# A change to a kernel

A Trainium2 kernel in raw Bass. Each change is traced through the code before it is run; then its result is given, and at the end why.

## The inputs

The reference program's inputs, by name, type and shape:

~~~text
x: float32 [4, 1024, 256]
cond_1024: float32 [4, 256]
ctx_1024: float32 [4, 77, 256]
L0_xcond_w_ada: float32 [256, 2304]
L0_xcond_b_ada: float32 [2304]
L0_xcond_w_qkv: float32 [256, 768]
L0_xcond_b_qkv: float32 [768]
L0_xcond_w_so: float32 [256, 256]
L0_xcond_b_so: float32 [256]
L0_xcond_w_q: float32 [256, 256]
L0_xcond_b_q: float32 [256]
L0_xcond_w_kv: float32 [256, 512]
L0_xcond_b_kv: float32 [512]
L0_xcond_w_co: float32 [256, 256]
L0_xcond_b_co: float32 [256]
L0_xcond_w_m1: float32 [256, 2048]
L0_xcond_b_m1: float32 [2048]
L0_xcond_w_m2: float32 [1024, 256]
L0_xcond_b_m2: float32 [256]
L1_xcond_Wq: float32 [256, 256]
L1_xcond_bq: float32 [256]
L1_xcond_Wkv: float32 [256, 512]
L1_xcond_bkv: float32 [512]
L1_xcond_Wp: float32 [256, 256]
L1_xcond_bp: float32 [256]
L1_xcond_Wss_q: float32 [256, 512]
L1_xcond_bss_q: float32 [512]
L1_xcond_Wss_kv: float32 [256, 512]
L1_xcond_bss_kv: float32 [512]
~~~

## The kernel

This version passes the check below. Parts that the changes do not touch are left out, as marked.

~~~python
from contextlib import ExitStack
import numpy as np
import concourse.bass as bass
from concourse import mybir
F32 = mybir.dt.float32
ALU = mybir.AluOpType
ACT = mybir.ActivationFunctionType
AX = mybir.AxisListType
BATCH, LEN, CH, HEADS, LC = 4, 1024, 256, 16, 77
P = 128
HD = CH // HEADS
KC = CH // P
HH = HEADS // KC
# ... lines 14 to 17 left out
PAIRS = HEADS * LC
HALF_PAIRS = HH * LC
HCH = -(-HALF_PAIRS // P)
NCH = KC * HCH
HALF_COLS = HCH * P
FULL = (HCH - 1) * P
TAIL = HALF_PAIRS - FULL
def chunk_heads(n):
    c, lo = n // HCH, n % HCH * P
    return [HH * c + i for i in range(lo // LC, min(lo + P - 1, HALF_PAIRS - 1) // LC + 1)]
H0 = [P * c // LC for c in range(NCH)]
NHM = max(min(P * c + P - 1, PAIRS - 1) // LC - H0[c] + 1 for c in range(NCH))
HP = HEADS // 2
QUAD = 32
ROWS = P // QUAD
LCP = 80
UNITS = 4
HU = HEADS // UNITS
CHUNK_PAIRS = [sorted({h // 2 for h in chunk_heads(n)}) for n in range(NCH)]
# ... lines 37 to 42 stand in the diff
COLS = [("mod_scale", 10), ("mod_shift", 10), ("bq_a", 2), ("bk_a", 2), ("bv_a", 2), ("bq_b", 2), ("bk_b", 2),
        ("bv_b", 2), ("bq_d", 2), ("bk_d", 2), ("bv_d", 2), ("bm1_a", HJ), ("bm1_b", HJ)]
# ... lines 45 to 48 left out
BANK = {
    "A.k": 6, "A.q": 5, "A.v": 7, "A.mT": 6, "A.PV": 5, "A.Y": 5, "B.th": 6, "B.q": 6, "B.PT0": 7, "B.PT1": 5,
    "B.PT2": 6, "B.PV": 4, "B.Y": 6, "C.th": 4, "C.up0": 7, "C.up1": 4, "C.up2": 5, "C.up3": 7, "C.up4": 4,
    "C.up5": 7, "C.up6": 6, "C.up7": 4, "C.dn0": 7, "D.th": 4, "D.q": 6, "D.PT0": 6, "D.PT1": 5, "D.PT2": 4,
    "D.PV": 7, "D.Y": 5, "A.th": 4,
# ... lines 54 to 60 stand in the diff
G_COPIES = 2
def block_kernel(nc, a, out):
    ctx = ExitStack()
    with ctx:
        def sb(name, shape, dt=F32, stack=ctx):
            return stack.enter_context(nc.sbuf_tensor(name, shape, dt))
        def sem(name):
            return ctx.enter_context(nc.semaphore(name))
        ps = ctx.enter_context(nc.psum_tensor("ps", [P, 8, 512], F32))
        wide = ps[:, 0:ROWS, :]
# ... lines 71 to 77 stand in the diff
        w_q = sb("w_q_sb", [P, KC, CH])
        w_qd = sb("w_qd_sb", [P, KC, CH])
        w_pd = sb("w_pd_sb", [P, KC, CH])
        cols = sb("cols_sb", [P, NCOLS])
        ident = sb("ident_sb", [P, P])
# ... lines 83 to 87 left out
        gate_mlp = sb("gate_mlp", [P, BATCH, CH])
        gate_b = sb("gate_b", [P, 3, BATCH, CH])
# ... lines 90 to 96 stand in the diff
        X, XN, XG, HT, ST, MV, VE, RS, NM = ({} for _ in range(9))
        QT, PR, PT, OT, DS, RC = ({} for _ in range(6))
# ... lines 99 to 108 left out
        def attention_work(s):
            QT[s] = sb(f"qT_{s}", [P, KC, P])
            OT[s] = sb(f"oT_{s}", [P, KC, P])
            RC[s] = sb(f"rc_{s}", [P, HEADS, 1])
# ... lines 113 to 117 left out
        va = sb("v_A", [P, HEADS, QUAD])
        MXA = sb("mx_A", [P, ROWS, 2, HD])
        PT["A"] = sb("pT_A", [P, ROWS, 4 * P])
        EV = sb("ev_A", [P, HEADS, QUAD])
        O = sb("o_A", [P, HEADS, HD])
        work("B")
        attention_work("B")
        MXB = sb("mx_B", [P, HEADS, TOPK])
        T16 = sb("top_B", [P, HEADS, TOPK])
        DS["B"] = sb("sum_B", [P, HEADS, 1])
        S = {"B": sb("scores_B", [P, HEADS, LC])}
        PR["B"] = sb("p_B", [P, NCH * P])
        DS["D"] = sb("sum_D", [P, HEADS, 1])
        MXD = sb("mx_D", [P, HEADS, 1])
        with ExitStack() as early:
            w_mod = sb("w_mod_sb", [P, KC, 20 * P], F32, early)
            w_gate = sb("w_gate_sb", [P, KC, 3 * CH], F32, early)
# ... lines 135 to 137 left out
        FOLD = [None, sb("fold2_D", [P, HEADS, LCP // 4])]
        with ExitStack() as early:
            condT = sb("condT_sb", [P, KC, BATCH], F32, early)
            scT = sb("scT", [P, KC, BATCH], F32, early)
# ... lines 142 to 169 stand in the diff
        work("C")
        SA = sb("silu_C", [P, HJ, P])
# ... lines 172 to 174 left out
        S["D"] = sb("scores_D", [P, HEADS, LCP])
        PR["D"] = sb("p_D", [P, NCH * P])
        PT["D"] = sb("pT_D", [P, NCH, P])
        FOLD[0] = sb("fold_D", [P, HEADS, LCP // 2])
        Y = sb("y_D", [P, CH])
        ld = {n: sem(f"ld_{n}") for n in ("cond", "small", "mod_a", "mod", "gate", "rows", "qkv", "so",
                                          "b", "kv_b", "kv_d", "up", "down", "d", "ctx")}
        silu_done, zeroed, masks_ok, rows_ok = (sem(n) for n in (
            "silu_done", "zeroed", "masks_ok", "rows_ok"))
        kbias_ok = sem("kbias_ok")
        mod_ps, mod_done, gate_ps, gate_done, gb_done, wo_done, tables_out = (sem(n) for n in (
            "mod_ps", "mod_done", "gate_ps", "gate_done", "gb_done", "wo_done", "tables_out"))
# ... lines 187 to 195 stand in the diff
        def numbered(name, n):
            return [sem(f"{name}_{k}") for k in range(n)]
# ... lines 198 to 202 left out
        k_ps, kb_ok, v_ps, v_ok = (sem(n) for n in ("k_ps", "kb_ok", "v_ps", "v_ok"))
        mxa_ok, mt_ps, qa_ok, st_ps, pa_ok, ev_ok, rca_ok, o_ok = (sem(n) for n in (
            "mxa_ok", "mt_ps", "qa_ok", "st_ps", "pa_ok", "ev_ok", "rca_ok", "o_ok"))
        sc_ok, sm_ok, e_ok, n_ok, pt_ps, pt_ok, rc_ok = (
            per_stage(n, "BD") for n in ("sc_ok", "sm_ok", "e_ok", "n_ok", "pt_ps", "pt_ok", "rc_ok"))
        top_ok = numbered("top_ok", UNITS)
        sum_last, rc_last, n_last = (sem(n) for n in ("sum_last", "rc_last", "n_last"))
        keep_ok, t16_ok, e16_ok, mxd_ok, fold_ok = (sem(n) for n in ("keep_ok", "t16_ok", "e16_ok", "mxd_ok", "fold_ok"))
        u_ps, sa_ok, g_ok = sem("u_ps"), sem("sa_ok"), sem("g_ok")
        xb_ok, xb_out, xt_in = sem("xb_ok"), sem("xb_out"), sem("xt_in")
        tmp_ok, yd_ok, y_out = sem("tmp_ok"), sem("yd_ok"), sem("y_out")
# ... lines 214 to 218 left out
        def batch(t):
            return t // TPB
        def mod_col(table, idx, t):
            return table[:, idx, batch(t):batch(t) + 1]
        def quad(g):
            return slice(QUAD * g, QUAD * (g + 1))
# ... lines 225 to 231 left out
        def first(t):
            return t == 0
# ... lines 234 to 246 left out
        def late_bank(t, name):
            return ps[:, place(t, name), :]
        block = ctx.enter_context(nc.Block())
        @block.sync
        def _(sp):
            def load_weights(dst, src, s):
                sp.dma_start(dst, src).then_inc(ld[s], 16)
            x_rows = a["x"].rearrange("b l c -> (b l) c")
            out_rows = out.rearrange("b l c -> (b l) c")
            def load_x(t):
                if t >= X_COPIES:
                    sp.wait_ge(xn_ok["A"], t + 1 - X_COPIES)
                    sp.wait_ge(xg_ok["A"], t + 1 - X_COPIES)
                for lo, hi, row in parts(t):
                    sp.dma_start(X["A"][lo:hi, t % X_COPIES, :], x_rows[row:row + hi - lo]).then_inc(x_load[t % X_COPIES], 16)
            def store_y(t):
# ... lines 263 to 285 stand in the diff
                load_weights(w_kv["D"][:], a["Wkv"], "kv_d")
            def move_input(t):
                sp.wait_ge(xb_ok, t)
                for i in range(ROWS):
                    sp.dma_start(turned[t % 2, :, :, :, i, :].rearrange("j k c q -> k c j q"),
                                 XB[quad(i), :].rearrange("k (c j q) -> k c j q", c=KC, j=ROWS)).then_inc(xb_out, 16)
                sp.wait_ge(xb_out, 16 * ROWS * t)
                sp.dma_start(XN["A"][:], turned[t % 2].rearrange("j k c i q -> (j k) (c i q)")).then_inc(xt_in, 16)
            def write_tables():
                sp.wait_ge(gate_done, 1)
                sp.dma_start(tables[0, 0:3].rearrange("n b c -> b n c"), gate_rows[:]).then_inc(tables_out, 16)
                sp.wait_ge(gb_done, 2)
                sp.dma_start(tables[0, 3:6].rearrange("n b c -> b n c"), bias_rows[:, 0:3, :]).then_inc(tables_out, 16)
                sp.dma_start(tables[0, 6, 0:1], bias_rows[0:1, 3, :]).then_inc(tables_out, 16)
            def spread(dst, n, s):
                src = tables[:, n].partition_broadcast(P).rearrange("p a b c -> p (a b) c")
                sp.dma_start(dst, src).then_inc(table_in[s], 16)
            def read_tables(s):
                if s == 0:
                    sp.wait_ge(tables_out, 16 * 3)
                spread(gate_mlp[:] if s == 2 else gate[:, s], s, s)
                spread(gate_b[:, s], 3 + s, s)
                if s == 2:
                    src = tables[:, 6, 0:1].partition_broadcast(P).rearrange("p a b c -> p (a b c)")
                    sp.dma_start(bp_row[:], src).then_inc(table_in[s], 16)
            def load_mlp_weights(n):
                if n == 0:
                    sp.wait_ge(mod_done, 5)
                    sp.wait_ge(gate_done, 1)
# ... lines 315 to 321 left out
            def fill():
                write_tables()
                read_tables(0)
# ... lines 325 to 338 stand in the diff
                load_next_x(6)
                load_mlp_weights(1)
# ... lines 341 to 377 left out
            load_weights(w_kv["B"][:], a["w_kv"], "kv_b")
            load_weights(ctxn[:], a["ctxn"], "ctx")
            load_weights(vmask[:], a["vmask"], "ctx")
# ... lines 381 to 386 left out
            sp.wait_ge(y_out, stored(TILES - 1))
        @block.gpsimd
        def _(pool):
            g = nc.gpsimd
            selfs = [0]
            def link(ins):
                selfs[0] += 1
                ins.then_inc(pool_self, 1)
                pool.wait_ge(pool_self, selfs[0])
            g.memset(half_neg[:], -0.5).then_inc(zeroed, 1)
            g.memset(neg_one[:], -1.0).then_inc(zeroed, 1)
            g.memset(eps[:, 0:1], EPS0).then_inc(zeroed, 1)
# ... lines 399 to 407 stand in the diff
            def set_up_masks():
                pool.wait_ge(ld["small"], 16 * 3)
                g.tensor_tensor(mask2[:], mask4[:, 0:2], mask4[:, 2:4], ALU.add).then_inc(masks_ok, 1)
                pool.wait_ge(masks_ok, 1)
            def set_up_keys(s):
                pool.wait_ge(ck_done[s], 1)
                for c in range(KC):
                    ins = g.tensor_tensor(KB[s][:, c], kT[s][:, c].unsqueeze(2).to_broadcast([P, BATCH, 2, LC]),
                                          mask2[:].unsqueeze(1).unsqueeze(3).to_broadcast([P, BATCH, 2, LC]), ALU.mult)
                ins.then_inc(kb_done[s], 1)
            def set_up_context_rstd():
# ... lines 419 to 446 stand in the diff
                    pool.wait_ge(xn_ok[s], t)
                g.tensor_tensor(VE[s][:, 0:1], MV[s][:, 1:2], eps[:, LN[s] // 3:LN[s] // 3 + 1], ALU.add).then_inc(rstd[s], 1)
                g.tensor_tensor(VE[s][:, 1:2], MV[s][:, 0:1], neg_one[:], ALU.mult).then_inc(rstd[s], 1)
# ... lines 450 to 452 left out
                g.tensor_tensor(NM[s][:], VE[s][:, 1:2], RS[s][:], ALU.mult).then_inc(rstd[s], 1)
            def add_bias(t, s):
# ... lines 455 to 458 left out
                if t >= X_COPIES:
                    if s == "C":
                        pool.wait_ge(x_in["D"], t + 1 - X_COPIES)
                    elif s == "D":
                        pool.wait_ge(yd_ok, t + 1 - X_COPIES)
                    else:
                        pool.wait_ge(x_in[NEXT[s]], t + 1 - X_COPIES)
# ... lines 466 to 473 stand in the diff
                pool.wait_ge(rca_ok, t + 1)
                if not first(t):
                    pool.wait_ge(ot_ok["A"], t)
                g.tensor_tensor(O[:], EV[:, :, 0:HD], RC["A"][:].to_broadcast([P, HEADS, HD]), ALU.mult).then_inc(o_ok, 1)
            def less_max(t, s, c):
                heads = half_heads(c)
                if s == "B":
# ... lines 481 to 484 left out
                    where = half_pairs("B", c).rearrange("p (h k) -> p h k", h=HH)
                    g.tensor_tensor(where, S["B"][:, heads, :], MXB[:, heads, 0:1].to_broadcast([P, HH, LC]),
                                    ALU.subtract).then_inc(sm_ok["B"], 1)
                else:
                    pool.wait_ge(mxd_ok, KC * t + c + 1)
                    where = S["D"][:, heads, 0:LC]
                    g.tensor_tensor(where, where, MXD[:, heads, :].to_broadcast([P, HH, LC]),
                                    ALU.subtract).then_inc(sm_ok["D"], 1)
            def top_less_max(t):
# ... lines 494 to 497 left out
                g.tensor_tensor(T16[:], MXB[:], MXB[:, :, 0:1].to_broadcast([P, HEADS, TOPK]), ALU.subtract).then_inc(t16_ok, 1)
            def fold_sums(t):
# ... lines 500 to 502 left out
                n = LCP // 2
                g.tensor_tensor(FOLD[0][:], S["D"][:, :, 0:n], S["D"][:, :, n:2 * n], ALU.add).then_inc(fold_ok, 1)
                n = LCP // 4
                pool.wait_ge(fold_ok, 2 * t + 1)
                g.tensor_tensor(FOLD[1][:], FOLD[0][:, :, 0:n], FOLD[0][:, :, n:2 * n], ALU.add).then_inc(fold_ok, 1)
            def normalise_weights(t, s, c):
# ... lines 509 to 512 left out
                rc = RC[s][:, half_heads(c), :].to_broadcast([P, HH, LC])
                where = half_pairs(s, c).rearrange("p (h k) -> p h k", h=HH)
                if s == "B":
                    pool.wait_ge(keep_ok, KC * t + c + 1)
                    src = where
                else:
# ... lines 519 to 521 left out
                    src = S["D"][:, half_heads(c), 0:LC]
                g.tensor_tensor(where, src, rc, ALU.mult).then_inc(n_ok[s], 1)
# ... lines 524 to 529 stand in the diff
                g.tensor_tensor(X["D"][:, t % X_COPIES, :], XG["C"][:, t % X_COPIES, :], TMP[:], ALU.add).then_inc(x_in["D"], 1)
            def fill():
                reciprocal_root(0, "A")
                set_up_masks()
# ... lines 534 to 546 stand in the diff
                top_less_max(0)
                less_max(0, "B", 1)
                reciprocal_root(1, "B")
                normalise_weights(0, "B", 0)
                add_bias(2, "A")
                add_bias(3, "A")
# ... lines 553 to 559 stand in the diff
                divide_a(2)
                top_less_max(1)
# ... lines 562 to 719 left out
        def _(act):
            sc = nc.scalar
            def set_up_keys(s):
                act.wait_ge(ck_ps[s], 1)
# ... lines 724 to 726 left out
                ins.then_inc(ck_done[s], 1)
            def set_up_values(s):
                act.wait_ge(cv_ps[s], 1)
                sc.copy(vn[s][:].rearrange("k (m n) c -> k m (n c)", m=2), pair_banks[0:LC]).then_inc(cv_done[s], 1)
            def set_up_context():
                act.wait_ge(ct_ps, 1)
# ... lines 733 to 746 left out
            def modulate(t, s):
                by_transfer = s == "A" and not first(t)
                if by_transfer:
                    act.wait_ge(xt_in, 16 * t)
                else:
# ... lines 752 to 757 stand in the diff
                                        scale=mod_col(scaleT, 2 * LN[s] + c, t), bias=mod_col(shiftT, 2 * LN[s] + c, t))
                ins.then_inc(h_ok[s], 1)
            def queries(t, s):
# ... lines 761 to 765 left out
                for c in range(KC):
                    ins = sc.activation(QT[s][:, c, :], late_bank(t, f"{s}.q")[:, c * P:(c + 1) * P], ACT.Identity, bias=col(BQ[s], c))
                ins.then_inc(q_ok[s], 1)
            def key_blocks(t):
                act.wait_ge(k_ps, t + 1)
                if first(t):
                    act.wait_ge(kbias_ok, KBIAS)
# ... lines 773 to 780 left out
            def values(t):
                act.wait_ge(v_ps, t + 1)
                if first(t):
                    act.wait_ge(zeroed, ZEROED)
                else:
                    act.wait_ge(pv_ps["A"], t)
                sc.copy(va[:, :, 0:HD], bank("A.v")[:, 0:CH].rearrange("p (h d) -> p h d", h=HEADS)).then_inc(v_ok, 1)
# ... lines 788 to 792 left out
            def output_t(t, s):
# ... lines 794 to 796 left out
                sc.copy(OT[s][:].rearrange("p c q -> p (c q)"), late_bank(t, f"{s}.PV")[:, 0:KC * P]).then_inc(ot_ok[s], 1)
            def copy_scores(t, s, c):
                act.wait_ge(s_ps[s], t + 1)
                if s == "B":
                    if not first(t):
                        for u in (2 * c, 2 * c + 1):
                            act.wait_ge(top_ok[u], 4 * t - 2)
                        act.wait_ge(sm_ok["B"], KC * t + c - 1)
# ... lines 805 to 811 stand in the diff
                sc.copy(where.rearrange("p (g j) k -> p g j k", g=ROWS),
                        wide[:, :, c * 2 * LC:(c + 1) * 2 * LC].rearrange("p g (j k) -> p g j k", j=2)).then_inc(sc_ok[s], 1)
            def exponentials(t, s, c):
                act.wait_ge(sm_ok[s], KC * t + c + 1)
                where = half_pairs("B", c) if s == "B" else S["D"][:, half_heads(c), 0:LC]
                sc.activation(where, where, ACT.Exp, scale=SCALE).then_inc(e_ok[s], 1)
            def top_exponentials(t):
                act.wait_ge(t16_ok, t + 1)
# ... lines 820 to 828 stand in the diff
                sc.copy(PT[s][:, lo:hi, :].rearrange("p c q -> p (c q)"),
                        late_bank(t, f"{s}.PT{k}")[:, 0:(hi - lo) * P]).then_inc(pt_ok[s], 1)
# ... lines 831 to 835 left out
            def fill():
# ... lines 837 to 845 left out
                set_up_values("B")
# ... lines 847 to 1201 left out
            act.wait_ge(ld["cond"], 16)
# ... lines 1203 to 1208 left out
        def _(dve):
            v = nc.vector
            def set_up_rows():
                dve.wait_ge(ld["small"], 16 * 3)
                v.tensor_reduce(sel[:], ident[:].rearrange("p (g r) -> p r g", g=ROWS), AX.X, ALU.add).then_inc(rows_ok, 1)
            def set_up_key_bias():
                dve.wait_ge(masks_ok, 1)
                dve.wait_ge(rows_ok, 1)
                for c in range(KC):
                    for j in range(2):
                        row = j * HD + c
                        v.scalar_tensor_tensor(out=kb_bias[:, c, j:j + 1], in0=mask2[:, 1 - j:2 - j], scalar=col("bk_a", c),
                                               in1=sel[:, row:row + 1], op0=ALU.mult, op1=ALU.subtract).then_inc(kbias_ok, 1)
            def set_up_context_statistics():
                dve.wait_ge(ld["ctx"], 16 * 3)
                for b in range(BATCH):
                    v.bn_stats(cst[:, b, :], ctxn[:, b, :]).then_inc(cstat, 1)
# ... lines 1226 to 1228 left out
            def set_up_context():
                dve.wait_ge(crstd, 1)
                for b in range(BATCH):
                    ins = v.tensor_scalar(ctxn[:, b, :], ctxn[:, b, :], cmv[:, b, 0:1], crs[:, b:b + 1],
                                          ALU.subtract, ALU.mult)
                ins.then_inc(cnorm, 1)
            def set_up_modulation(ln):
                dve.wait_ge(mod_ps, ln + 1)
                if ln == 0:
                    dve.wait_ge(ld["small"], 16 * 3)
                mod = ps[:, ln % 2, 0:16].rearrange("p (m i b) -> p m i b", m=2, b=BATCH)
                for m, (table, name) in enumerate(((scaleT, "mod_scale"), (shiftT, "mod_shift"))):
                    ins = v.scalar_tensor_tensor(
                        out=table[:, 2 * ln:2 * ln + 2, :], in0=mod[:, m], scalar=1.0 - m,
                        in1=cols[:, COL[name] + 2 * ln:COL[name] + 2 * ln + 2].unsqueeze(2).to_broadcast([P, KC, BATCH]),
                        op0=ALU.add, op1=ALU.add)
                ins.then_inc(mod_done, 1)
            def set_up_gate():
                dve.wait_ge(gate_ps, 1)
                dve.wait_ge(ld["rows"], 16)
# ... lines 1249 to 1254 stand in the diff
                w = (w_so, w_co)[n]
                for k in range(KC):
                    ins = v.tensor_tensor(w_out["AB"[n]][:, k], w[:, k].unsqueeze(1).to_broadcast([P, BATCH, CH]),
                                          gate[:, n], ALU.mult)
                ins.then_inc(wo_done, 1)
            def spread_value_bias():
                dve.wait_ge(ld["small"], 16 * 3)
                for n, name in enumerate(("bv_a", "bv_b", "bv_d")):
                    ins = v.tensor_copy(bv_rep[:, n], cols[:, COL[name]:COL[name] + KC].unsqueeze(2).to_broadcast([P, KC, BATCH]))
                ins.then_inc(bv_ok, 1)
            def set_up_bias():
                dve.wait_ge(bias_ps, 1)
                dve.wait_ge(ld["rows"], 16)
                v.tensor_tensor(bias_rows[:, 0:2, :].rearrange("b n c -> b (n c)"), ps[0:BATCH, 0, :],
                                rows[:, 3:5, :].rearrange("b n c -> b (n c)"), ALU.add).then_inc(bias_done, 1)
                v.tensor_tensor(bias_rows[:, 3, :], ps[0:BATCH, 1, 0:CH], rows[:, 6, :], ALU.add).then_inc(bias_done, 1)
                dve.wait_ge(gate_done, 1)
                dve.wait_ge(bias_done, 2)
                v.tensor_tensor(bias_rows[:, 0:2, :], gate_rows[:, 0:2, :], bias_rows[:, 0:2, :], ALU.mult).then_inc(gb_done, 1)
                v.tensor_tensor(bias_rows[:, 2, :], gate_rows[:, 2, :], rows[:, 5, :], ALU.mult).then_inc(gb_done, 1)
# ... lines 1275 to 1289 left out
            def maxima_a(t, c):
                dve.wait_ge(s_ps["A"], t + 1)
                if first(t):
                    dve.wait_ge(zeroed, ZEROED)
# ... lines 1294 to 1307 left out
            def turn_outputs(t):
# ... lines 1309 to 1311 left out
                v.transpose(EV[:].rearrange("p n r -> p (n r)"), bank("A.PV")).then_inc(ev_ok, 1)
                dve.wait_ge(ev_ok, t + 1)
                v.reciprocal(RC["A"][:], EV[:, :, HD:HD + 1]).then_inc(rca_ok, 1)
# ... lines 1315 to 1319 left out
            def select(t, u, step):
# ... lines 1321 to 1330 left out
                if first(t) and step == 1:
                    dve.wait_ge(mod_ps, 5)
# ... lines 1333 to 1339 stand in the diff
                    elif step == 1:
                        ins = v.match_replace(R[:, h, :], MXB[:, h, 0:8], S["B"][:, h, :], LOW)
                    elif step == 2:
# ... lines 1343 to 1346 left out
            def keep_chosen(t, c):
# ... lines 1348 to 1351 left out
                v.scalar_tensor_tensor(out=w, in0=R[:, half_heads(c), :].rearrange("p h k -> p (h k)"), scalar=LOW,
                                       in1=w, op0=ALU.is_equal, op1=ALU.mult).then_inc(keep_ok, 1)
            def half_sums(t, c):
                dve.wait_ge(e_ok["D"], KC * t + c + 1)
                return v.tensor_reduce(DS["D"][:, half_heads(c), 0], S["D"][:, half_heads(c), 0:LC], AX.X, ALU.add)
# ... lines 1357 to 1361 left out
            def normalise_second_half(t):
                dve.wait_ge(rc_last, KC)
                dve.wait_ge(pt_ps["D"], 3 * t)
                v.tensor_tensor(half_pairs("D", 1).rearrange("p (h k) -> p h k", h=HH), S["D"][:, half_heads(1), 0:LC],
                                RC["D"][:, half_heads(1), :].to_broadcast([P, HH, LC]), ALU.mult).then_inc(n_last, 1)
# ... lines 1367 to 1392 left out
            def less_max_from_psum(t, c):
                dve.wait_ge(mxd_ok, KC * t + c + 1)
                dve.wait_ge(n_ok["D"], KC * t + c - 1)
                most = MXD[:, half_heads(c), :].rearrange("p (g j) k -> p g j k", g=ROWS).to_broadcast([P, ROWS, 2, LC])
                v.tensor_tensor(S["D"][:, half_heads(c), 0:LC].rearrange("p (g j) k -> p g j k", g=ROWS),
                                scores_in_psum(c), most, ALU.subtract).then_inc(sm_ok["D"], 1)
            def maxima_d(t, c):
# ... lines 1400 to 1402 left out
                v.tensor_reduce(MXD[:, half_heads(c), 0], S["D"][:, half_heads(c), 0:LC], AX.X, ALU.max).then_inc(mxd_ok, 1)
            def residual(t, s):
                dve.wait_ge(y_ps[s], t + 1)
                dve.wait_ge(xg_ok[s], t + 1)
                y = late_bank(t, f"{s}.Y")[:, 0:CH]
# ... lines 1408 to 1412 left out
                nxt = NEXT[s]
                if t >= X_COPIES:
# ... lines 1415 to 1424 stand in the diff
                                       in1=SA[:, j, :], op0=ALU.add, op1=ALU.mult).then_inc(g_ok, 1)
            def gated(t):
# ... lines 1427 to 1431 left out
                v.tensor_tensor(TMP[:], bank("C.dn0")[:, 0:CH], gate_mlp[:, batch(t), :], ALU.mult).then_inc(tmp_ok, 1)
            def fill():
# ... lines 1434 to 1447 left out
                statistics(2, "A")
                turn_back(0)
# ... lines 1450 to 1455 stand in the diff
                set_up_modulation(4)
                statistics(3, "A")
# ... lines 1458 to 1469 left out
                select(0, 2, 2)
                turn_outputs(1)
                select(0, 2, 3)
                select(0, 3, 1)
                select(0, 3, 2)
# ... lines 1475 to 1480 stand in the diff
                keep_chosen(0, 0)
                residual(1, "A")
# ... lines 1483 to 1847 left out
            dve.wait_ge(zeroed, ZEROED)
# ... lines 1849 to 1854 left out
        def _(pe):
            mm = nc.tensor.matmul
            WIDE = 0
            held = dict.fromkeys((WIDE, 4, 5, 6, 7))
            def claim(n, until):
                if held[n]:
                    pe.wait_ge(*held[n])
                held[n] = until
            def set_up_modulation(ln):
                if ln == 0:
                    pe.wait_ge(silu_done, 1)
                    pe.wait_ge(ld["mod_a"], 16)
                elif ln == 1:
                    pe.wait_ge(ld["mod"], 32)
# ... lines 1869 to 1874 left out
            def set_up_gates():
                pe.wait_ge(silu_done, 1)
                pe.wait_ge(ld["gate"], 16)
# ... lines 1878 to 1882 left out
            def set_up_keys(s):
                if s == "B":
                    pe.wait_ge(ld["ctx"], 16 * 3)
                    pe.wait_ge(ld["kv_b"], 16)
                else:
                    pe.wait_ge(kv_hT, 1)
                    pe.wait_ge(ld["kv_d"], 16)
                claim(WIDE, (ck_done[s], 1))
                src = ctxT if s == "B" else kvT
                for c in range(KC):
                    for k in range(KC):
                        ins = mm(pair_banks[:, c, 0:BATCH * LC], w_kv[s][:, k, c * P:(c + 1) * P],
                                 src[:, k].rearrange("p b k -> p (b k)"), start=(k == 0), stop=(k == KC - 1))
                ins.then_inc(ck_ps[s], 1)
            def set_up_values(s):
                if s == "B":
                    pe.wait_ge(ld["ctx"], 16 * 3)
                    pe.wait_ge(ld["kv_b"], 16)
                else:
                    pe.wait_ge(kv_hT, 1)
                    pe.wait_ge(ld["kv_d"], 16)
                claim(WIDE, (cv_done[s], 1))
                src = ctxT if s == "B" else kvT
                for b in range(BATCH):
                    for k in range(KC):
# ... lines 1908 to 1913 stand in the diff
                for c in range(KC):
                    for b in range(BATCH):
                        ins = nc.tensor.transpose(pair_banks[:, c, b * LC:(b + 1) * LC], ctxn[:, b, c * P:(c + 1) * P],
                                                  ident[0:LC, 0:LC])
                ins.then_inc(ct_ps, 1)
            def set_up_bias():
                pe.wait_ge(bv_ok, 1)
                pe.wait_ge(ld["so"], 16 * 3)
                claim(WIDE, (bias_done, 2))
                for n, w in enumerate((w_so, w_co, w_pd)):
                    for k in range(KC):
                        ins = mm(ps[0:BATCH, n // 2, n % 2 * CH:(n % 2 + 1) * CH], bv_rep[:, n, k, :], w[:, k, :],
                                 start=(k == 0), stop=(k == KC - 1))
                ins.then_inc(bias_ps, 1)
            def transpose_h(t, s):
                pe.wait_ge(xn_ok[s], t + 1)
                if first(t) and s == "A":
                    pe.wait_ge(ld["small"], 16 * 3)
                claim(place(t, f"{s}.th"), (h_ok[s], t + 1))
                for c in range(KC):
                    ins = nc.tensor.transpose(late_bank(t, f"{s}.th")[:, c * P:(c + 1) * P], XN[s][:, c * P:(c + 1) * P], ident[:])
                ins.then_inc(h_ps[s], 1)
            def project_q(t, s):
                pe.wait_ge(h_ok[s], t + 1)
                if first(t):
                    pe.wait_ge(ld[{"A": "qkv", "B": "b", "D": "d"}[s]], 16)
# ... lines 1940 to 1946 left out
            def project_k(t):
                pe.wait_ge(h_ok["A"], t + 1)
                if first(t):
                    pe.wait_ge(ld["qkv"], 16)
# ... lines 1951 to 1956 left out
            def project_v(t):
                pe.wait_ge(h_ok["A"], t + 1)
                if first(t):
                    pe.wait_ge(ld["qkv"], 16)
# ... lines 1961 to 1974 left out
            def transpose_max(t):
                pe.wait_ge(mxa_ok, KC * t + KC)
                claim(BANK["A.mT"], (qa_ok, t + 1))
                nc.tensor.transpose(bank("A.mT")[:, 0:P], MXA[:].rearrange("p g j r -> p (g j r)"), ident[:]).then_inc(mt_ps, 1)
# ... lines 1979 to 1989 left out
            def weigh_values_a(t):
# ... lines 1991 to 1994 left out
                for c in range(KC):
                    for m in range(2):
                        at = (2 * c + 1 - m) * P
                        for q in range(ROWS):
                            ins = mm(blocks[quad(q), c, m], va[:, HH * c + 2 * q + m, :],
                                     PT["A"][:, q, at:at + P].rearrange("p (b i) -> p b i", b=ROWS), start=True, stop=True)
                ins.then_inc(pv_ps["A"], 1)
            def scores(t, s):
                pe.wait_ge(q_ok[s], t + 1)
                if first(t):
                    pe.wait_ge(kb_done[s], 1)
                claim(WIDE, (sc_ok[s], KC * t + KC))
                for c in range(KC):
                    for g in range(ROWS):
                        ins = mm(wide[:, g, c * 2 * LC:(c + 1) * 2 * LC], QT[s][quad(g), c, :],
                                 KB[s][quad(g), c, batch(t)].rearrange("p j k -> p (j k)"), start=True, stop=True)
                ins.then_inc(s_ps[s], 1)
            def transpose_p(t, s, k):
# ... lines 2013 to 2018 left out
                claim(place(t, f"{s}.PT{k}"), (pt_ok[s], 3 * t + k + 1))
                lo, hi = PT_CHUNKS[k]
                for n in range(lo, hi):
# ... lines 2022 to 2027 stand in the diff
                    pe.wait_ge(vb_done[s], 1)
                claim(place(t, f"{s}.PV"), (ot_ok[s], t + 1))
                for c in range(KC):
# ... lines 2031 to 2037 stand in the diff
                pe.wait_ge(ot_ok[s], t + 1)
                if first(t) and s != "D":
                    pe.wait_ge(wo_done, 1 + LN[s])
                claim(place(t, f"{s}.Y"), (yd_ok if s == "D" else x_in[NEXT[s]], t + 1))
                for k in range(KC):
                    w = w_pd[:, k, :] if s == "D" else w_out[s][:, k, batch(t), :]
                    ins = mm(late_bank(t, f"{s}.Y")[:, 0:CH], OT[s][:, k, :], w, start=(k == 0), stop=(k == KC - 1))
                ins.then_inc(y_ps[s], 1)
            def up(t, j):
                pe.wait_ge(h_ok["C"], t + 1)
                if first(t):
                    pe.wait_ge(ld["up"], 16 * KC)
                claim(BANK[f"C.up{j}"], (g_ok, HJ * t + j + 1))
                for half in range(2):
                    for k in range(KC):
                        m = half * HID + j * P
                        ins = mm(bank(f"C.up{j}")[:, half * P:(half + 1) * P], w_m1[:, k, m:m + P],
                                 HT["C"][:, t % HT_COPIES["C"], k, :], start=(k == 0), stop=(k == KC - 1))
                ins.then_inc(u_ps, 1)
            def down(t, half):
                if half == 0:
                    claim(BANK["C.dn0"], (tmp_ok, t + 1))
                    if first(t):
                        pe.wait_ge(ld["down"], 16)
                pe.wait_ge(g_ok, HJ * t + (half + 1) * HJ // 2)
                for j in range(half * HJ // 2, (half + 1) * HJ // 2):
                    ins = mm(bank("C.dn0")[:, 0:CH], G[:, t % G_COPIES, j, :], w_m2[:, j, :], start=(j == 0), stop=(j == HJ - 1))
                if half == 1:
                    ins.then_inc(y_ps["C"], 1)
            def fill():
# ... lines 2068 to 2080 left out
                set_up_values("B")
                set_up_modulation(2)
                project_v(1)
# ... lines 2084 to 2089 stand in the diff
                project_q(0, "B")
                set_up_modulation(4)
# ... lines 2092 to 2095 left out
                weigh_values_a(1)
                project_k(2)
# ... lines 2098 to 2103 stand in the diff
                project_v(2)
                project_q(1, "B")
# ... lines 2106 to 2403 left out
def _laid_out(i):
# ... lines 2405 to 2412 left out
    flat = np.concatenate([bada[1], bada[4], bada[7], bq[0], bk[0], bada[0], bada[3], bada[6], bq[1], bk[1],
# ... lines 2414 to 2445 left out
~~~

## The check

Each version is built for the chip and then run in the instruction-level simulator with its race detector on. The run must end, and the outputs must be finite and agree with the reference within bounds. A version can fail by a data race, a semaphore race, a deadlock, NaN or inf, wrong values, a read of memory that it has not written, or a refusal by the build. The simulator fills memory that was never written with NaN and refuses most reads of bytes that still belong to an earlier tile.

## Change 1, to the kernel above

~~~diff
--- before.py
+++ after.py
@@ -37,6 +37,9 @@
 PAIR_CHUNKS = [[(n, CHUNK_PAIRS[n].index(p)) for n in range(NCH) if p in CHUNK_PAIRS[n]] for p in range(HP)]
 PT_CHUNKS = [(0, 4), (4, 8), (8, NCH)]
 PT_HALVES = [0, 1, 1]
+CHUNK_WIDTH = [2 * HD * len(CHUNK_PAIRS[m]) for m in range(HCH)]
+VALUE_BANK = [3, 0, 1, 2, 3]
+VALUE_COL = [0, 0, 0, 0, KC * BATCH * CHUNK_WIDTH[0]]
 SCALE = 1.0 / float(HD) ** 0.5
 LOW = -3.0e38
 EPS0, EPS1 = 1e-6, 1e-5
@@ -54,7 +57,7 @@
 }
 LATE_PLACES = {(1, "D.th"): 7, (2, "D.th"): 6, (1, "D.q"): 7, (3, "D.q"): 5, (2, "D.PT0"): 7, (3, "D.PT0"): 4, (1, "D.PT2"): 7, (1, "D.PV"): 6, (1, "D.Y"): 4, (2, "D.Y"): 7}
 FILL = 8
-ZEROED = 11
+ZEROED = 9
 KBIAS = 4
 X_COPIES = 2
 HT_COPIES = {"A": 2, "B": 1, "C": 2, "D": 1}
@@ -71,7 +74,6 @@
         pair_banks = ps[:, 0:2, :]
         tables = nc.dram_tensor("row_tables", [1, 7, BATCH, CH], F32, kind="Internal").ap()
         turned = nc.dram_tensor("xn_turned", [2, ROWS, QUAD, KC, ROWS, QUAD], F32, kind="Internal").ap()
-        scratch = {s: nc.dram_tensor(f"v_flat_{s}", [BATCH, HEADS, LC, HD], F32, kind="Internal").ap() for s in "BD"}
         def bank(name):
             return ps[:, BANK[name], :]
         w_qkv = sb("w_qkv_sb", [P, KC, 3 * CH])
@@ -90,7 +92,7 @@
         bp_row = sb("bp_row", [P, CH])
         w_out = {s: sb(f"w_out_{s}", [P, KC, BATCH, CH]) for s in "AB"}
         KB = {s: sb(f"kblk_{s}", [P, KC, BATCH, 2, LC]) for s in "BD"}
-        vblk = {s: sb(f"vblk_{s}", [P, BATCH, NCH, 2, QUAD]) for s in "BD"}
+        vblk = {s: sb(f"vblk_{s}", [P, 4, 512]) for s in "BD"}
         half_neg = sb("half_neg", [P, BATCH])
         neg_one = sb("neg_one", [P, 1])
         eps = sb("eps", [P, 2])
@@ -142,28 +144,27 @@
             bv_rep = sb("bv_rep", [P, 3, KC, BATCH], F32, early)
             gate_rows = sb("gate_rows", [BATCH, 3, CH], F32, early)
             bias_rows = sb("bias_rows", [BATCH, 4, CH], F32, early)
-            w_kv, vn, vf, kT = {}, {}, {}, {}
-            w_kv["B"] = sb("w_kv_B_sb", [P, KC, 2 * CH], F32, early)
+            rows = sb("rows_sb", [BATCH, 7, CH], F32, early)
+            w_kv, vn, kT = {}, {}, {}
             ctxT = sb("ctxT_sb", [P, KC, BATCH, LC], F32, early)
-            rows = sb("rows_sb", [BATCH, 7, CH], F32, early)
-            ctxn = sb("ctx_sb", [LC, BATCH, CH], F32, early)
             kT["B"] = sb("kT_B", [P, KC, BATCH, LC], F32, early)
             vn["B"] = sb("v_nat_B", [LC, BATCH, CH], F32, early)
-            vf["B"] = sb("v_flat_sb_B", [P, BATCH, NCH, HD], F32, early)
+            ctxn = sb("ctx_sb", [LC, BATCH, CH], F32, early)
             gate = sb("gate", [P, 2, BATCH, CH], F32, early)
             w_so = sb("w_so_sb", [P, KC, CH], F32, early)
             w_co = sb("w_co_sb", [P, KC, CH], F32, early)
+            w_kv["B"] = sb("w_kv_B_sb", [P, KC, 2 * CH], F32, early)
             w_kv["D"] = w_kv["B"]
             kvT = sb("kvT", [P, KC, BATCH, LC], F32, early)
             kT["D"] = sb("kT_D", [P, KC, BATCH, LC], F32, early)
             vn["D"] = sb("v_nat_D", [LC, BATCH, CH], F32, early)
-            vf["D"] = sb("v_flat_sb_D", [P, BATCH, NCH, HD], F32, early)
             cst = sb("ctx_st", [LC, BATCH, 6], F32, early)
             cmv = sb("ctx_mv", [LC, BATCH, 2], F32, early)
             cve = sb("ctx_ve", [LC, BATCH], F32, early)
             crs = sb("ctx_rstd", [LC, BATCH], F32, early)
             vmask = sb("vmask_sb", [P, NCH, NHM], F32, early)
-            pair_mask = sb("pair_mask", [P, NCH, 4], F32, early)
+            slot_mask = sb("slot_mask", [P, HCH, 4], F32, early)
+            wrapped = sb("wrapped_ident", [LC, 3, LC], F32, early)
             sel = sb("sel", [P, QUAD], F32, early)
         R = sb("scores_left_B", [P, HEADS, LC])
         PT["B"] = sb("pT_B", [P, NCH, P])
@@ -187,9 +188,10 @@
         table_in = [sem(f"table_in_{s}") for s in "ABC"]
         cstat, crstd, cnorm, ct_ps, kv_hT = (sem(n) for n in ("cstat", "crstd", "cnorm", "ct_ps", "kv_hT"))
         bv_ok, bias_ps, bias_done = sem("bv_ok"), sem("bias_ps"), sem("bias_done")
-        ck_ps, ck_done, cv_ps, cv_done, v_out, v_in, kb_done, vb_done, pad_ok = (
+        ck_ps, ck_done, cv_ps, cv_done, vp_ps, kb_done, vb_done = (
             {s: sem(f"{n}_{s}") for s in "BD"}
-            for n in ("ck_ps", "ck_done", "cv_ps", "cv_done", "v_out", "v_in", "kb_done", "vb_done", "pad_ok"))
+            for n in ("ck_ps", "ck_done", "cv_ps", "cv_done", "vp_ps", "kb_done", "vb_done"))
+        pad_ok, vmask_ok = sem("pad_ok"), sem("vmask_ok")
         pool_self = sem("pool_self")
         def per_stage(name, stages="ABCD"):
             return {s: sem(f"{name}_{s}") for s in stages}
@@ -263,23 +265,6 @@
                 sp.wait_ge(yd_ok, t + 1)
                 for lo, hi, row in parts(t):
                     sp.dma_start(out_rows[row:row + hi - lo], Y[lo:hi, :]).then_inc(y_out, 16)
-            def set_up_flat(s, part):
-                if part == 0:
-                    sp.wait_ge(cv_done[s], 1)
-                    for b in range(BATCH):
-                        sp.dma_start(scratch[s][b].rearrange("h k d -> k h d"),
-                                     vn[s][:, b, :].rearrange("k (h d) -> k h d", h=HEADS)).then_inc(v_out[s], 16)
-                    return
-                sp.wait_ge(v_out[s], 16 * BATCH)
-                sp.wait_ge(zeroed, ZEROED)
-                for b in range(BATCH):
-                    flat = scratch[s][b].rearrange("(c h) k d -> c (h k) d", c=KC)
-                    into = vf[s][:, b].rearrange("p (c m) d -> p c m d", c=KC)
-                    for c in range(KC):
-                        sp.dma_start(into[:, c, 0:HCH - 1, :],
-                                     flat[c, 0:FULL].rearrange("(m p) d -> p m d", p=P)).then_inc(v_in[s], 16)
-                    sp.dma_start(into[0:TAIL, :, HCH - 1, :],
-                                 flat[:, FULL:HALF_PAIRS].rearrange("c p d -> p c d")).then_inc(v_in[s], 16)
             def load_context_weights():
                 sp.wait_ge(ck_ps["B"], 1)
                 sp.wait_ge(cv_ps["B"], 1)
@@ -325,14 +310,10 @@
                 move_input(1)
                 load_next_x(2)
                 load_next_x(3)
-                set_up_flat("B", 0)
-                set_up_flat("B", 1)
                 load_context_weights()
                 move_input(2)
                 read_tables(1)
-                set_up_flat("D", 0)
                 load_mlp_weights(0)
-                set_up_flat("D", 1)
                 load_next_x(4)
                 move_input(3)
                 load_next_x(5)
@@ -399,9 +380,7 @@
             g.memset(eps[:, 1:2], EPS1).then_inc(zeroed, 1)
             g.memset(va[:], 1.0).then_inc(zeroed, 1)
             g.memset(MXA[:], 0.0).then_inc(zeroed, 1)
-            g.memset(vf["B"][:], 0.0).then_inc(zeroed, 1)
-            g.memset(vf["D"][:], 0.0).then_inc(zeroed, 1)
-            g.memset(pair_mask[:], 0.0).then_inc(zeroed, 1)
+            g.memset(slot_mask[:], 0.0).then_inc(zeroed, 1)
             for c in range(KC):
                 g.memset(PR["B"][:, c * HALF_COLS + HALF_PAIRS:(c + 1) * HALF_COLS], 0.0).then_inc(zeroed, 1)
             pool.wait_ge(zeroed, ZEROED)
@@ -419,28 +398,22 @@
                 pool.wait_ge(cstat, 2 * BATCH)
                 link(g.tensor_scalar(cve[:], cmv[:, :, 1], EPS1, None, ALU.add))
                 g.tensor_tensor(crs[:], cve[:], half_neg[0:LC, :], ALU.pow).then_inc(crstd, 1)
-            def set_up_values(s):
-                pool.wait_ge(v_in[s], 16 * (KC + 1) * BATCH)
+            def set_up_value_masks():
+                pool.wait_ge(ld["small"], 16 * 3)
                 pool.wait_ge(ld["ctx"], 16 * 3)
-                if s == "B":
-                    for n in range(NCH):
-                        m, has = n % HCH, len(chunk_heads(n))
-                        ins = g.tensor_copy(pair_mask[:, n, H0[m] % 2:H0[m] % 2 + has], vmask[:, m, 0:has])
-                    link(ins)
-                for b in range(BATCH):
-                    ins = g.tensor_tensor(vblk[s][:, b].rearrange("p c m (n d) -> p c (m n) d", n=2),
-                                          vf[s][:, b].unsqueeze(2).to_broadcast([P, NCH, 4, HD]),
-                                          pair_mask[:].unsqueeze(3).to_broadcast([P, NCH, 4, HD]), ALU.mult)
-                ins.then_inc(vb_done[s], 1)
-                if s == "D":
-                    pool.wait_ge(kb_done["D"], 1)
-                    pool.wait_ge(vb_done["D"], 1)
-                    pool.wait_ge(wo_done, 2)
-                    pool.wait_ge(tables_out, 16 * 3)
-                    for c in range(KC):
-                        g.memset(PR["D"][:, c * HALF_COLS + HALF_PAIRS:(c + 1) * HALF_COLS], 0.0).then_inc(pad_ok["D"], 1)
-                    g.memset(S["D"][:, :, LC:LCP], 0.0).then_inc(pad_ok["D"], 1)
-                    pool.wait_ge(pad_ok["D"], 3)
+                for m in range(HCH):
+                    has = len(chunk_heads(m))
+                    g.tensor_copy(slot_mask[:, m, H0[m] % 2:H0[m] % 2 + has], vmask[:, m, 0:has]).then_inc(vmask_ok, 1)
+                g.tensor_copy(wrapped[:], ident[0:LC, 0:LC].unsqueeze(1).to_broadcast([LC, 3, LC])).then_inc(vmask_ok, 1)
+            def clear_pads():
+                pool.wait_ge(kb_done["D"], 1)
+                pool.wait_ge(vb_done["D"], 1)
+                pool.wait_ge(wo_done, 2)
+                pool.wait_ge(kbias_ok, KBIAS)
+                for c in range(KC):
+                    g.memset(PR["D"][:, c * HALF_COLS + HALF_PAIRS:(c + 1) * HALF_COLS], 0.0).then_inc(pad_ok, 1)
+                g.memset(S["D"][:, :, LC:LCP], 0.0).then_inc(pad_ok, 1)
+                pool.wait_ge(pad_ok, 3)
             def reciprocal_root(t, s):
                 pool.wait_ge(stats[s], 2 * t + 2)
                 if not first(t):
@@ -466,8 +439,10 @@
                 if first(t):
                     n = min(LN[s], 2)
                     pool.wait_ge(table_in[n], 48 if n == 2 else 32)
-                    if s in "CD":
-                        pool.wait_ge(pad_ok["D"], 3)
+                    if s == "C":
+                        pool.wait_ge(ct_ps, 1)
+                        pool.wait_ge(kb_done["B"], 1)
+                        pool.wait_ge(vp_ps["B"], 1)
                 bias = bp_row[:] if s == "D" else gate_b[:, LN[s], batch(t), :]
                 g.tensor_tensor(XG[s][:, t % X_COPIES, :], X[s][:, t % X_COPIES, :], bias, ALU.add).then_inc(xg_ok[s], 1)
             def divide_a(t):
@@ -524,6 +499,8 @@
             def add_residual(t):
                 pool.wait_ge(tmp_ok, t + 1)
                 pool.wait_ge(xg_ok["C"], t + 1)
+                if first(t):
+                    pool.wait_ge(wo_done, 2)
                 if t >= X_COPIES:
                     pool.wait_ge(xn_ok["D"], t + 1 - X_COPIES)
                     pool.wait_ge(xg_ok["D"], t + 1 - X_COPIES)
@@ -534,13 +511,13 @@
                 add_bias(0, "A")
                 reciprocal_root(1, "A")
                 add_bias(1, "A")
+                set_up_value_masks()
                 reciprocal_root(2, "A")
                 divide_a(0)
                 reciprocal_root(0, "B")
                 set_up_keys("B")
                 set_up_context_rstd()
                 less_max(0, "B", 0)
-                set_up_values("B")
                 reciprocal_root(3, "A")
                 add_bias(0, "B")
                 divide_a(1)
@@ -553,7 +530,7 @@
                 set_up_keys("D")
                 normalise_weights(0, "B", 1)
                 add_bias(1, "B")
-                set_up_values("D")
+                clear_pads()
                 reciprocal_root(4, "A")
                 less_max(1, "B", 0)
                 less_max(1, "B", 1)
@@ -752,6 +729,9 @@
                     act.wait_ge(h_ps[s], t + 1)
                 if first(t):
                     act.wait_ge(mod_done, LN[s] + 1)
+                if first(t) and s == "C":
+                    act.wait_ge(kb_done["B"], 1)
+                    act.wait_ge(vp_ps["B"], 1)
                 for c in range(KC):
                     src = (XN["A"] if by_transfer else late_bank(t, f"{s}.th"))[:, c * P:(c + 1) * P]
                     ins = sc.activation(HT[s][:, t % HT_COPIES[s], c, :], src, ACT.Identity,
@@ -805,7 +785,7 @@
                     where = S["B"][:, half_heads(c), :]
                 else:
                     if first(t):
-                        act.wait_ge(pad_ok["D"], 3)
+                        act.wait_ge(pad_ok, 3)
                     else:
                         act.wait_ge(n_ok["D"], KC * t + c - 1)
                     where = S["D"][:, half_heads(c), 0:LC]
@@ -820,9 +800,11 @@
                 sc.activation(T16[:], T16[:], ACT.Exp, scale=SCALE).then_inc(e16_ok, 1)
             def weights_t(t, s, k):
                 act.wait_ge(pt_ps[s], 3 * t + k + 1)
-                if first(t):
-                    act.wait_ge(pad_ok["D"], 3)
-                    act.wait_ge(wo_done, 2)
+                if first(t) and s == "B":
+                    act.wait_ge(gb_done, 2)
+                    act.wait_ge(tables_out, 16 * 3)
+                elif first(t):
+                    act.wait_ge(pad_ok, 3)
                 else:
                     act.wait_ge(pv_ps[s], t)
                 lo, hi = PT_CHUNKS[k]
@@ -1249,6 +1231,17 @@
                 v.tensor_tensor(gate_rows[:].rearrange("b n c -> b (n c)"),
                                 ps[0:BATCH, 0:2, :].rearrange("b m c -> b (m c)")[:, 0:3 * CH],
                                 rows[:, 0:3, :].rearrange("b n c -> b (n c)"), ALU.add).then_inc(gate_done, 1)
+            def set_up_values(s):
+                dve.wait_ge(vmask_ok, HCH + 1)
+                dve.wait_ge(vp_ps[s], 1)
+                for m in range(HCH):
+                    w, at = CHUNK_WIDTH[m], VALUE_COL[m]
+                    where = slice(at, at + KC * BATCH * w)
+                    ins = v.tensor_tensor(vblk[s][:, VALUE_BANK[m], where].rearrange("p (n j d) -> p n j d", j=w // HD, d=HD),
+                                          ps[:, VALUE_BANK[m], where].rearrange("p (n j d) -> p n j d", j=w // HD, d=HD),
+                                          slot_mask[:, m, 0:w // HD].unsqueeze(1).unsqueeze(3).to_broadcast([P, KC * BATCH, w // HD, HD]),
+                                          ALU.mult)
+                ins.then_inc(vb_done[s], 1)
             def set_up_output_weights(n):
                 dve.wait_ge(table_in[n], 32)
                 dve.wait_ge(ld["so"], 16 * 3)
@@ -1333,7 +1326,6 @@
                     dve.wait_ge(gate_ps, 1)
                     dve.wait_ge(bias_ps, 1)
                     dve.wait_ge(tables_out, 16 * 3)
-                    dve.wait_ge(kbias_ok, KBIAS)
                 for h in range(u * HU, (u + 1) * HU):
                     if step == 0:
                         ins = v.max(MXB[:, h, 0:8], S["B"][:, h, :])
@@ -1415,10 +1407,13 @@
                     dve.wait_ge(xn_ok[nxt], t + 1 - X_COPIES)
                     dve.wait_ge(xg_ok[nxt], t + 1 - X_COPIES)
                 if first(t) and s == "B":
-                    dve.wait_ge(pad_ok["D"], 3)
+                    dve.wait_ge(gb_done, 2)
                 v.tensor_tensor(X[nxt][:, t % X_COPIES, :], y, XG[s][:, t % X_COPIES, :], ALU.add).then_inc(x_in[nxt], 1)
             def hidden(t, j):
                 dve.wait_ge(sa_ok, HJ * t + j + 1)
+                if first(t) and j == 0:
+                    dve.wait_ge(wo_done, 2)
+                    dve.wait_ge(ct_ps, 1)
                 if t >= G_COPIES:
                     dve.wait_ge(y_ps["C"], t + 1 - G_COPIES)
                 v.scalar_tensor_tensor(out=G[:, t % G_COPIES, j, :], in0=bank(f"C.up{j}")[:, P:2 * P], scalar=col("bm1_b", j),
@@ -1450,6 +1445,7 @@
                 set_up_modulation(2)
                 residual(0, "A")
                 statistics(0, "B")
+                set_up_values("B")
                 set_up_modulation(3)
                 maxima_a(1, 0)
                 maxima_a(1, 1)
@@ -1475,6 +1471,7 @@
                 set_up_output_weights(1)
                 select(0, 0, 3)
                 turn_back(1)
+                set_up_values("D")
                 select(0, 3, 3)
                 row_sums(0, "B")
                 select(0, 1, 3)
@@ -1908,6 +1905,17 @@
                         ins = mm(pair_banks[0:LC, b // 2, (b % 2) * CH:(b % 2 + 1) * CH], src[:, k, b, :],
                                  w_kv[s][:, k, CH:2 * CH], start=(k == 0), stop=(k == KC - 1))
                 ins.then_inc(cv_ps[s], 1)
+            def place_values(s):
+                pe.wait_ge(cv_done[s], 1)
+                pe.wait_ge(vmask_ok, HCH + 1)
+                claim(WIDE, (vb_done[s], 1))
+                turn = wrapped[:].rearrange("k n i -> k (n i)")
+                for m in range(HCH):
+                    w, at, begin = CHUNK_WIDTH[m], VALUE_COL[m], P * m % LC
+                    pairs = 2 * HD * CHUNK_PAIRS[m][0]
+                    ins = mm(ps[:, VALUE_BANK[m], at:at + KC * BATCH * w], turn[:, begin:begin + P],
+                             vn[s][:].rearrange("k b (c w) -> k (b c) w", c=KC)[:, :, pairs:pairs + w], start=True, stop=True)
+                ins.then_inc(vp_ps[s], 1)
             def set_up_context():
                 pe.wait_ge(cnorm, 1)
                 claim(WIDE, (kv_hT, 1))
@@ -2022,6 +2030,10 @@
                     ins = nc.tensor.transpose(late_bank(t, f"{s}.PT{k}")[:, (n - lo) * P:(n - lo + 1) * P],
                                               PR[s][:, n * P:(n + 1) * P], ident[:])
                 ins.then_inc(pt_ps[s], 1)
+            def value_block(s, t, n, slot):
+                c, m = n // HCH, n % HCH
+                at = VALUE_COL[m] + (batch(t) * KC + c) * CHUNK_WIDTH[m] + slot * QUAD
+                return vblk[s][:, VALUE_BANK[m], at:at + QUAD]
             def weigh_values(t, s):
                 pe.wait_ge(pt_ok[s], 3 * t + 3)
                 if first(t):
@@ -2031,7 +2043,7 @@
                     for step in range(2):
                         for j in range(ROWS):
                             n, slot = PAIR_CHUNKS[ROWS * c + j][step]
-                            ins = mm(late_bank(t, f"{s}.PV")[quad(j), c * P:(c + 1) * P], vblk[s][:, batch(t), n, slot, :],
+                            ins = mm(late_bank(t, f"{s}.PV")[quad(j), c * P:(c + 1) * P], value_block(s, t, n, slot),
                                      PT[s][:, n, :], start=(step == 0), stop=(step == 1))
                 ins.then_inc(pv_ps[s], 1)
             def project_o(t, s):
@@ -2084,6 +2096,7 @@
                 project_o(0, "A")
                 project_k(1)
                 project_q(1, "A")
+                place_values("B")
                 set_up_modulation(3)
                 transpose_h(0, "B")
                 scores_a(1)
@@ -2098,6 +2111,7 @@
                 set_up_values("D")
                 project_q(2, "A")
                 project_o(1, "A")
+                place_values("D")
                 set_up_keys("D")
                 scores_a(2)
                 transpose_h(1, "B")
~~~

### Trace

1. Hunks in order.
   - Constants: CHUNK_WIDTH, VALUE_BANK and VALUE_COL appear; ZEROED goes 11→9.
   - DRAM `scratch` goes; `vblk` becomes [P,4,512].
   - The early region is reordered: `vf` and `pair_mask` go, `slot_mask` and `wrapped` come.
   - Semaphores: v_out and v_in go, vp_ps and vmask_ok come, pad_ok becomes a single one.
   - SP: `set_up_flat` is removed.
   - Pool: fewer memsets, `set_up_value_masks`, `clear_pads`, altered waits in `add_bias` and `add_residual`.
   - ACT: first-tile waits in `modulate`, `copy_scores`, `weights_t`.
   - DVE: `set_up_values`; waits in `select`, `residual`, `hidden`.
   - PE: `place_values`, `value_block`.

2. Constants. HALF_PAIRS = 616 and HCH = 5. CHUNK_PAIRS for m = 0..4 are {0},{0,1},{1,2},{2,3},{3}, so the widths are 32,64,64,64,32. KC*BATCH*w is 256,512,512,512,256. Bank 3 holds m=0 at 0:256 and m=4 at 256:512; banks 0,1,2 are filled whole. No output crosses a 2 KiB bank and no column of `vblk` is left unwritten.

3. Does the matmul place the right keys? `begin = P*m % LC` is 0,51,25,76,50, and begin+128 is at most 204, inside 231. Column begin+p of `turn` is the identity column (begin+p)%77, so output row p gets `vn` row (128m+p)%77, the key of that pair. `pairs` is 0,0,32,64,96 and pairs+w is at most 128. Stationary is 77×128 and moving has 8*w ≤ 512 columns: legal sizes, fp32 into PSUM. The moving operand has dims (8,w) against a flat output of the same count and order. The Trainium skill does not say that a builder refuses this.

4. Two `start=True` groups share bank 3. The Trainium skill's PSUM page states that `first_mm` clears bits, not data. m=0 is a finished one-matmul group at other columns when m=4 starts, so its values stay.

5. Masks. H0 is 0,1,3,4,6; the slices are 0:2, 1:4, 1:3, 0:3, 0:2. For m=1, heads 1,2,3 among pairs 0,1 are slots 1,2,3; for m=3, heads 4,5,6 are slots 0,1,2. The rest stays 0 from `g.memset(slot_mask[:], 0.0)`. Rows of m=4 past 104 meet zero pad columns of PR, so finite values there do no harm. `value_block` uses (batch*KC+c)*w + slot*32, the same (b c) order as the matmul. The last case, batch 3, c=1, m=4, slot 0, is 256+224 = 480, ending at 512.

6. Counts. Zeroed increments: half_neg, neg_one, two eps, va, MXA, slot_mask, two PR pads = 9. vmask_ok: five copies and `wrapped` = 6 = HCH+1. pad_ok: 2+1 = 3. `wrapped` and `slot_mask` have their writer before PE and DVE read them, through the vmask_ok wait. `ident` and `vmask` are covered by the small and ctx waits.

7. The DVE operation has one PSUM input and one SBUF input, writes SBUF, and uses three free dims [8,j,16], as `less_max_from_psum` does. vp_ps sits on the last matmul, and the Trainium skill's TensorE page says that matmuls complete in order. `claim(WIDE, (vb_done[s], 1))` keeps the next WIDE writer away until DVE has read the banks.

8. Deadlock at B? PE runs project_q(1,"A"), place_values("B"), set_up_modulation(3). DVE runs residual(0,"A"), statistics(0,"B"), set_up_values("B"), set_up_modulation(3). Formerly DVE's modulation 3 already needed PE past project_q(1,"A"). Pool's masks follow add_bias(1,"A") and precede divide_a(0). This closes.

9. Deadlock at D? PE runs project_o(1,"A"), place_values("D"), set_up_keys("D"). DVE does set_up_values("D") right after turn_back(1), and its next PE need, residual(1,"A"), also asks for project_o(1,"A"). The new demand is cv_done["D"] before that DVE point; ACT's copy for D stands in left-out lines. PE issues those value matmuls before project_q(2,"A"). No printed line puts a later DVE result ahead of the ACT copy. Pool's set_up_keys("D") and clear_pads come afterwards and block nothing here.

10. Reuse of early bytes, offsets from the region's start without padding: bias_rows 3232–7328, rows to 14496, ctxT to 16960, kT_B to 19424, vn_B to 23520, ctxn to 27616, gate to 35808, w_so and w_co to 39904, w_kv to 44000. R is 0–4928 and PT["B"] 4928–10048.
    - R: does losing kbias_ok matter? `sel` lies near 54 KB, beyond R.
    - PT["B"]: bias_rows and rows; the ACT waits `gb_done, 2` and `tables_out, 16 * 3` cover the DVE and DMA reads.

11. Stage C buffers fall on rows, ctxT, kT_B, vn_B, ctxn and gate, in an order partly left out. X["C"] comes from residual(0,"B"), which needs y_ps["B"]. That needs scores B (kb_done["B"]), weigh_values B (vb_done["B"], hence vp_ps and cv_ps) and project_o B (wo_done 2). gb_done is waited on explicitly. So every later C write follows the last reads of these tensors; ct_ps is earlier in PE order. `hidden` and `add_residual` wait for wo_done as well.

12. clear_pads waits for kb_done D, vb_done D, wo_done 2 and kbias_ok. Those cover kT_D, kvT, vn_D, w_kv and gate, and through table_in also w_so and the row tables (tables_out ← gb_done ← bias_done ← bias_ps). ACT's S["D"] and PT["D"] writes wait for `pad_ok, 3`; PR["D"] and FOLD[0] are written by Pool after its own wait. Y comes after stage D data.

13. The removed SP block took its v_in and scratch waits along; nothing printed still reads those names. `load_context_weights` keeps its ck_ps and cv_ps waits before overwriting w_kv. SBUF shrinks: each vblk goes from 10240 to 8192 bytes and two vf go, against 924 for `wrapped`.

14. Forecast: no fault follows from the printed lines. The riskiest new access is the DVE read of banks 0–3 while PE moves on to set_up_keys("D"), closed by `claim(WIDE, (vb_done[s], 1))`. The residual doubt is ACT's unseen order for cv_done["D"] and the matmul's differing ranks. The version is expected to pass.

Verdict before the run: it passes the check (chance of passing: 77 in 100).

### Result

The version passed the check.

## Why change 1 passed

A near version deadlocked:

~~~text
DeadlockException: Deadlock detected!
simulate(): machine quiescent with 12 timeline(s) still parked — deadlock:
  Core 0: DVE waits for PE, PE waits for DVE.
  Core 0: DVE is stuck at I-7608 (TensorTensor, kernel.py:1240): vp_ps_D (Sem147) is 0 and must be >= 1. PE I-14126 (Matmult, kernel.py:1916) would add 1, but comes 8 instructions after I-14116, where PE is stuck.
  Core 0: PE is stuck at I-14116 (EventSemaphore, just before kernel.py:2056): ot_ok_A (Sem196) is 1 and must be >= 2. DVE I-7624 (StreamTranspose, kernel.py:1312) would add 1, but comes 13 instructions after I-7608, where DVE is stuck; 30 more instructions would add to it.
[cut]
~~~

From that version to this one:

~~~diff
--- before.py
+++ after.py
@@ -1469,8 +1469,8 @@
                 select(0, 3, 1)
                 select(0, 3, 2)
-                set_up_values("D")
                 set_up_output_weights(1)
                 select(0, 0, 3)
                 turn_back(1)
+                set_up_values("D")
                 select(0, 3, 3)
                 row_sums(0, "B")
~~~

The easiest break was the position of `set_up_values("D")` on the DVE queue. That call waits for `vp_ps["D"]`, which PE raises only on the last matmul of `place_values("D")`. PE issues `project_o(1, "A")` first, and that opens with `pe.wait_ge(ot_ok[s], t + 1)`, here `ot_ok["A"]` at 2.

In the near version DVE reached `set_up_values("D")` ahead of `turn_back(1)`. The message gives both halves of the cycle: DVE parked at I-7608 with vp_ps_D at 0, and PE parked at I-14116 with ot_ok_A at 1, needing 2. The increment was DVE's own I-7624, a StreamTranspose 13 instructions after I-7608. The body of `turn_back` is not printed, so its identity with I-7624 is likely; moving the call below `turn_back(1)` removed the deadlock.

The passing version has `turn_back(1)` and then `set_up_values("D")`. The second increment is issued before DVE parks, PE gets through `project_o(1, "A")`, and `place_values("D")` raises vp_ps_D. The deciding rule comes from the code and the message: a queue parked on a semaphore must not hold, further down, an increment that its producer needs. The simulator pass settles nothing about timing on a chip.

The trace in hindsight. The forecast was right. Step 9 decided it: it set `place_values("D")` behind `project_o(1,"A")` and saw that `set_up_values("D")` stands "right after turn_back(1)". It did not add that PE's `project_o` waits for `ot_ok["A"]` at 2, or that DVE supplies this increment, so the fact that makes the position safe went unnamed.

One detail is wrong, without consequence: step 13 gives the removed SP block a `v_in` wait, but that block only raised `v_in`; the wait for it stood in Pool's removed `set_up_values`. Step 9 rested on left-out lines for ACT's copy that raises `cv_done["D"]`, and step 11 on a partly unseen buffer order. The result settles for the simulator both doubts that step 14 left open: the order of `cv_done["D"]`, and the matmul's differing ranks, which the build accepted.

To carry over. When a new cross-engine wait is inserted into an in-order queue, list the waits the producer meets before its increment, and check that each increment this same queue owes them stands above the insertion point.
